# A change to a kernel

A Trainium2 kernel in raw Bass. Each change is traced through the code before it is run; then its result is given, and at the end why.

## The inputs

The reference program's inputs, by name, type and shape:

~~~text
x: float32 [4, 1024, 512]
ctx_768: float32 [4, 2048, 384]
mask_BxS_bf1: bool [4, 1024]
mask_BxS2_bf1: bool [4, 2048]
L0_attn_Wq: float32 [512, 512]
L0_attn_bq: float32 [512]
L0_attn_Wk: float32 [512, 512]
L0_attn_bk: float32 [512]
L0_attn_Wv: float32 [512, 512]
L0_attn_bv: float32 [512]
L0_attn_Wo: float32 [512, 512]
L0_attn_bo: float32 [512]
L0_xattn_Wq: float32 [512, 128]
L0_xattn_Wk: float32 [384, 128]
L0_xattn_Wv: float32 [384, 512]
L0_xattn_W_film_in: float32 [512, 1024]
L0_xattn_b_film_in: float32 [1024]
L0_xattn_W_film_out: float32 [512, 1024]
L0_xattn_b_film_out: float32 [1024]
L0_xattn_g_norm_in: float32 [512]
L0_xattn_b_norm_in: float32 [512]
L0_xattn_g_norm_out: float32 [512]
L0_xattn_b_norm_out: float32 [512]
L0_xattn_g_ffn: float32 [512]
L0_xattn_b_ffn: float32 [512]
L0_xattn_W1: float32 [512, 2048]
L0_xattn_b1: float32 [2048]
L0_xattn_W2: float32 [2048, 512]
L0_xattn_b2: float32 [512]
L0_xattn_log_dt: float32 [512]
L0_xattn_A_re: float32 [512, 64]
L0_xattn_A_im: float32 [512, 64]
L0_xattn_C_re: float32 [512, 64]
L0_xattn_C_im: float32 [512, 64]
L0_xattn_D_skip: float32 [512]
L0_xattn_mod_gate: float32 []
L0_ffn_W_exp: float32 [512, 2048]
L0_ffn_b_exp: float32 [2048]
L0_ffn_up_weights: float32 [11, 1024, 2, 2]
L0_ffn_up_bias: float32 [2048]
L0_ffn_down_weights: float32 [11, 1024, 2, 2]
L0_ffn_W_con: float32 [2048, 512]
L0_ffn_b_con: float32 [512]
L0_ffn_down_bias: float32 [512]
~~~

## The kernel

This version passes the check below. Parts that the changes do not touch are left out, as marked.

~~~python
import math
from contextlib import ExitStack
import numpy as np
import concourse.bass as bass
from concourse import mybir
F32 = mybir.dt.float32
F32R = mybir.dt.float32r
BF16 = mybir.dt.bfloat16
U8 = mybir.dt.uint8
ALU = mybir.AluOpType
ACT = mybir.ActivationFunctionType
AX = mybir.AxisListType
P = 128
B, S, D = 4, 1024, 512
DC = D // P
TILES = B * S // P
TPB = S // P
S2, DV = 2048, 384
VC = DV // P
GC = S2 // P
HEADS, DH = 4, 32
HID = 2048
HC = HID // P
TOPK = 32
# ... lines 25 to 31 stand in the diff
        self.nc, self.ctx, self.name, self.sems = nc, ctx, name, []
    def sb(self, name, shape, dt=F32):
        return self.ctx.enter_context(self.nc.sbuf_tensor(f"{self.name}_{name}", shape, dt))
    def psum(self, name, shape, dt=F32):
        return self.ctx.enter_context(self.nc.psum_tensor(f"{self.name}_{name}", shape, dt))
    def sem(self, name):
        self.sems.append(self.ctx.enter_context(self.nc.semaphore(f"{self.name}_{name}")))
        return self.sems[-1]
    def clear(self):
        with self.nc.Block() as block:
            @block.gpsimd
            def _(pool):
                for s in self.sems:
                    pool.sem_clear(s)
def rows(ap, start, n):
    return ap[bass.ds(start, n)]
def mm3(pe, out, w_hi, w_lo, m_hi, m_lo, start, stop):
    pe.matmul(out, w_hi, m_lo, start=start, stop=False)
    pe.matmul(out, w_lo, m_hi, start=False, stop=False)
    return pe.matmul(out, w_hi, m_hi, start=False, stop=stop)
def stage_taps(nc, A, tap_rows, taps_out):
    R = 32
    ROUND = 12582912.0
    LEVELS = 10
    TURN_1 = 6.28125
    TURN_2 = 0.0019350051879882812
    TURN_3 = 2.0 * math.pi - TURN_1 - TURN_2
    G = 16
    with ExitStack() as ctx:
        st = Stage(nc, ctx, "tp")
        sb, psum, sem = st.sb, st.psum, st.sem
        ident = sb("ident", [P, P])
        ldt = sb("ldt", [P, 1])
        dsk = sb("dsk", [P, DC])
        par = sb("par", [P, 4, NST])
        dt = sb("dt", [P, 3])
        dt_bits = sb("dt_bits", [P, 1], mybir.dt.int32)
        z = sb("z", [P, 6, LEVELS, NST])
        z_bits = sb("z_bits", [P, LEVELS, NST], mybir.dt.int32)
        lam = sb("lam", [P, LEVELS // 2, 2, NST])
        big = sb("big", [P, 5, 2, NST])
        w = sb("w", [P, 12, NST])
        ones = sb("ones", [P, NST])
        tab = [sb(f"tab{i}", [P, R, 2, NST]) for i in range(2)]
        tmp = [sb(f"tmp{i}", [P, 2, R // 2, NST]) for i in range(2)]
        tabT = [sb(f"tabT{i}", [P, R, P]) for i in range(2)]
        krow = sb("krow", [R, P, R])
        kd = sb("kd", [P, S])
        kT = sb("kT", [P, 2, P])
        ps_t = psum("ps_t", [P, 2, 4, P])
        ps_k = psum("ps_k", [R, 2, G, R])
        ps_o = psum("ps_o", [P, 2, 512])
        s_id = sem("identity")
        s_ld = sem("loaded")
        s_dsk = sem("skip_loaded")
        s_pow = sem("powers")
        s_tab = [sem(f"table{i}") for i in range(2)]
        s_tr = sem("transposed")
# ... lines 90 to 98 left out
        def grow(eng, table, t, power, n):
            for k in range(n.bit_length() - 1):
# ... lines 101 to 104 left out
                for part, (x, y, op) in enumerate(((pr, pi, ALU.subtract), (pi, pr, ALU.add))):
# ... lines 106 to 110 left out
        with nc.Block() as block:
# ... lines 112 to 190 left out
            def _(dve):
# ... lines 192 to 225 left out
                for c in range(DC):
# ... lines 227 to 254 left out
                    half = LEVELS // 2
                    if c >= 1:
                        dve.wait_ge(s_tab[1], c)
                    tt(lam[:, :, 0, :], X[:, 0:half], CO[:, 0:half], ALU.mult)
                    tt(lam[:, :, 1, :], X[:, 0:half], SI[:, 0:half], ALU.mult)
                    tt(big[:, :, 0, :], X[:, half:], CO[:, half:], ALU.mult)
                    dve.scalar_tensor_tensor(out=big[:, :, 1, :], in0=X[:, half:], scalar=-1.0, in1=SI[:, half:],
# ... lines 262 to 268 left out
                    tt(W[7], W[5], W[6], ALU.subtract)
# ... lines 270 to 284 left out
                    tt(W[5], W[5], W[6], ALU.subtract)
# ... lines 286 to 303 left out
        sb, psum, sem = st.sb, st.psum, st.sem
# ... lines 305 to 531 left out
def stage_attention(nc, A, x1_out, qt_out):
    SLOTS = 4
    with ExitStack() as ctx:
        st = Stage(nc, ctx, "at")
        sb, psum, sem = st.sb, st.psum, st.sem
# ... lines 537 to 633 left out
        with nc.Block() as block:
# ... lines 635 to 669 left out
            def _(pe):
# ... lines 671 to 728 left out
                def scores(b, j):
                    k, i = j % 2, b * TPB + j
                    pe.wait_ge(s_tc, i + 1)
                    pe.wait_ge(s_sc, i)
                    for c in range(DC):
                        last = pe.matmul(ps_s[:, 0:2 * P], tT[:, c, :], xT[:, k, c, :], start=(c == 0), stop=(c == DC - 1))
                    last.then_inc(s_s, 1)
# ... lines 736 to 741 left out
                def cross_q(i):
                    pe.wait_ge(s_x1Tc, i + 1)
                    pe.wait_ge(s_crow, min(i + 3, TILES) if isinstance(i, int) else i + 3)
# ... lines 745 to 748 left out
                def tile(b, j, first, last):
# ... lines 750 to 768 left out
                    if not last:
                        scores(*after(b, j, 1))
                        if not (isinstance(b, int) and i + 2 >= TILES):
# ... lines 772 to 779 left out
                scores(0, 0)
                x_turned(0, 1)
                batches(pe, tile)
                x1_turned(TILES - 1, 1)
                cross_q(TILES - 1)
            @block.scalar
            def _(act):
# ... lines 787 to 807 left out
                def scores_copied(i, k):
                    act.wait_ge(s_s, i + 1)
                    act.wait_ge(s_crow, i + 1)
                    act.activation(sc[:, k, :], ps_s[:, 0:2 * P], ACT.Identity, bias=crow[:, k, :], scale=SCALE).then_inc(s_sc, 1)
                def exponentials(i, k):
                    act.wait_ge(s_mx, i + 1)
                    act.wait_ge(s_att, i)
                    act.activation(p1[:, :], sc[:, k, 64:64 + P], ACT.Exp, bias=mx[:, k, 0:1], accum_out=den[:, k, 0:1])
                    act.activation(p2[0:64, :], sc[0:64, k, 0:P], ACT.Exp, bias=mx[0:64, k, 1:2], accum_out=den[0:64, k, 1:2])
                    act.activation(p2[64:128, :], sc[64:128, k, P:2 * P], ACT.Exp, bias=mx[64:128, k, 1:2],
                                   accum_out=den[64:128, k, 1:2]).then_inc(s_p, 1)
# ... lines 819 to 831 left out
                def tile(b, j, first, last):
# ... lines 833 to 843 left out
                    if not last:
                        scores_copied(i + 1, 1 - k)
                        if not (isinstance(b, int) and i + 2 >= TILES):
                            x_copied(i + 2, k)
                        exponentials(i + 1, 1 - k)
# ... lines 849 to 853 left out
                exponentials(0, 0)
                batches(act, tile)
                x1_copied(TILES - 1)
                q_hi(TILES - 1, 1, TILES // 2 - 1)
                store(TILES - 1, 1)
                for k in range(2):
                    act.wait_ge(s_st[k], 16 * TILES // 2)
                    act.wait_ge(s_sq[k], 32 * TILES // 2)
            @block.vector
            def _(dve):
# ... lines 864 to 880 left out
                def queries_copied(i, k):
                    dve.wait_ge(s_t, i + 1)
                    dve.wait_ge(s_s, i)
                    dve.tensor_scalar(crow[:, k, :], ps_c[:, 0:1], bqk[:, 0:1], SCALE, ALU.add, ALU.mult).then_inc(s_crow, 1)
# ... lines 885 to 910 left out
                def q_lo(i, k):
                    dve.wait_ge(s_qh, i + 1)
                    dve.tensor_tensor(qhl[:, k, 1, :], ps_c[:, P:2 * P], qhl[:, k, 0, :].bitcast(F32), ALU.subtract)\
                       .then_inc(s_ql, 1)
                def tile(b, j, first, last):
# ... lines 916 to 934 left out
                    dve.tensor_scalar(x1[:, k, :], res[:, :], mv[:, 0:1], rstd[:, 0:1], ALU.subtract, ALU.mult)\
# ... lines 936 to 939 left out
                q_lo(TILES - 1, 1)
        st.clear()
def stage_keys(nc, A, kt_out, km_out):
    GROUPS = B * S2 // 512
    with ExitStack() as ctx:
        st = Stage(nc, ctx, "ky")
        sb, psum, sem = st.sb, st.psum, st.sem
# ... lines 947 to 968 left out
        with nc.Block() as block:
# ... lines 970 to 1005 left out
                    if not first:
                        pe.wait_ge(s_lo, g - 1)
                    for c in range(VC):
                        last = pe.matmul(ps_k[:, k, :], wk[:, c, :], cT[:, k, c, :], start=(c == 0), stop=(c == VC - 1))
                    last.then_inc(s_k, 1)
                turn(0, 0, 1)
                turn(1, 1, 1)
                project(0, 0, first=True)
                with pe.Fori(1, GROUPS // 2) as j:
                    turn(2 * j, 0, j + 1)
                    project(2 * j - 1, 1)
                    turn(2 * j + 1, 1, j + 1)
                    project(2 * j, 0)
                project(GROUPS - 1, 1)
            @block.scalar
            def _(act):
                def copies(g, k):
                    if not (isinstance(g, int) and g < 2):
                        act.wait_ge(s_k, g - 1)
                    for c in range(VC):
                        act.wait_ge(s_t, VC * g + c + 1)
                        act.activation(cT[:, k, c, :], ps_t[:, c, :], ACT.Copy).then_inc(s_tc, 1)
                def hi(g, k, stores):
                    act.wait_ge(s_k, g + 1)
                    act.wait_ge(s_st[k], 16 * stores)
                    act.activation(khl[:, k, 0, :], ps_k[:, k, :], ACT.Copy).then_inc(s_hi, 1)
                def store(g, k):
                    act.wait_ge(s_lo, g + 1)
                    act.dma_start(kt_out[:, :, bass.ds(g * 512, 512)].rearrange("h p g -> p h g"),
                                  khl[:, k, :, :].bitcast(F32)).then_inc(s_st[k], 16)
                copies(0, 0)
                copies(1, 1)
                hi(0, 0, 0)
                with act.Fori(1, GROUPS // 2) as j:
                    copies(2 * j, 0)
                    store(2 * j - 2, 0)
                    hi(2 * j - 1, 1, j - 1)
                    copies(2 * j + 1, 1)
                    store(2 * j - 1, 1)
                    hi(2 * j, 0, j)
                store(GROUPS - 2, 0)
                hi(GROUPS - 1, 1, GROUPS // 2 - 1)
                store(GROUPS - 1, 1)
                for k in range(2):
                    act.wait_ge(s_st[k], 16 * GROUPS // 2)
            @block.vector
            def _(dve):
                dve.wait_ge(s_ms, 16)
                dve.tensor_scalar(mask[:, :], mask_u8[:, :], BIG, -BIG, ALU.mult, ALU.add).then_inc(s_mask, 1)
                with dve.Fori(0, GROUPS // 2) as j:
                    for k in range(2):
                        dve.wait_ge(s_hi, 2 * j + k + 1)
                        dve.tensor_tensor(khl[:, k, 1, :], ps_k[:, k, :], khl[:, k, 0, :].bitcast(F32), ALU.subtract).then_inc(s_lo, 1)
        st.clear()
def stage_cross(nc, A, qt_in, kt_in, km_in, ac_out):
    SEGS = 32
    SEG = S2 // SEGS
    KEEP = 3
# ... lines 1064 to 1069 stand in the diff
        sb, psum, sem = st.sb, st.psum, st.sem
        ident = sb("ident", [P, P])
        raw = sb("raw", [P, 2, 2, DV])
        ctx_hl = sb("ctx_hl", [P, 2, GC, DV], F32R)
        ks = sb("ks", [P, HEADS, S2], F32R)
        qs = sb("qs", [P, 2, HEADS, P], F32R)
        ones = sb("ones", [P, 1])
        s_buf = sb("s_buf", [P, 2, HEADS, S2])
        prob = sb("prob", [P, 2, S2])
        cand = sb("cand", [P, HEADS, 2 * BACK])
        cand_b = sb("cand_b", [P, HEADS, NW])
        top = sb("top", [P, 2, HEADS, TOPK])
# ... lines 1082 to 1087 stand in the diff
        rec = sb("rec", [P, HEADS])
        diag = sb("diag", [P, HEADS, P])
        a32 = sb("a32", [P, 2, 4, P])
        aT = sb("aT", [P, 2, GC, P], F32R)
        ac = sb("ac", [P, 2, DV])
        ps_s = psum("ps_s", [P, 4, 512])
        ps_t = psum("ps_t", [P, 2, 4, P])
        ps_ac = psum("ps_ac", [P, DV])
        ps_f = psum("ps_f", [1, HEADS])
        s_const = sem("constants")
        s_raw = [sem(f"raw_loaded{k}") for k in range(2)]
        s_chi = sem("ctx_hi")
        s_clo = sem("ctx_lo")
        s_ks = [sem(f"k_stacked{h}") for h in range(HEADS)]
        s_qs = [sem(f"q_stacked{k}") for k in range(2)]
        s_s = sem("scores_done")
        s_sc = sem("scores_copied")
        s_cand = sem("row_flags_done")
        s_f = sem("flags_summed")
        s_chk = sem("tops_final")
        s_den = sem("denominator")
# ... lines 1109 to 1114 stand in the diff
        s_a32 = sem("attn_copied")
        s_ac = sem("mix_done")
        s_acc_c = sem("mix_copied")
        s_st = [sem(f"mix_stored{k}") for k in range(2)]
        with nc.Block() as block:
            @block.sync
            def _(sp):
                def keys(b, h):
                    if b >= 1:
                        sp.wait_ge(s_s, HEADS * (TPB * b - 1) + h + 1)
                    for q in range(3):
                        sp.dma_start(ks[32 * q:32 * q + 32, h, :].bitcast(F32),
                                     kt_in[q % 2][h * DH:(h + 1) * DH, b * S2:(b + 1) * S2]).then_inc(s_ks[h], 16)
                    sp.dma_start(ks[96:97, h, :].bitcast(F32), km_in[b:b + 1, :]).then_inc(s_ks[h], 16)
                def queries(t):
                    if t >= 2:
                        sp.wait_ge(s_s, HEADS * (t - 1))
                    for q in range(3):
                        sp.dma_start(qs[32 * q:32 * q + 32, t % 2, :, :].bitcast(F32),
                                     qt_in[q // 2].rearrange("(h e) t -> e h t", e=DH)[:, :, t * P:(t + 1) * P]
                                     ).then_inc(s_qs[t % 2], 16)
                def context(b, g):
                    i = 8 * b + g
                    if i >= 2:
                        sp.wait_ge(s_clo, i - 1)
                    sp.dma_start(raw[:, g % 2, :, :],
                                 A["ctx_768"][b][g * 256:(g + 1) * 256, :].rearrange("(n p) v -> p n v", p=P)
                                 ).then_inc(s_raw[g % 2], 16)
                def store(t):
                    sp.wait_ge(s_acc_c, t + 1)
                    sp.dma_start(rows(ac_out, t * P, P), ac[:, t % 2, :]).then_inc(s_st[t % 2], 16)
                sp.wait_ge(s_const, 3)
                queries(0)
                for h in range(HEADS):
                    keys(0, h)
                queries(1)
                context(0, 0)
                context(0, 1)
                for t in range(TILES):
                    b = t // TPB
                    if t + 2 < TILES:
                        queries(t + 2)
                    if t % TPB == TPB - 2 and b + 1 < B:
                        for h in range(HEADS):
                            keys(b + 1, h)
                        context(b + 1, 0)
                        context(b + 1, 1)
                    if t % TPB == 0:
                        for g in range(2, 8):
                            context(b, g)
                    if t >= 1:
                        store(t - 1)
                store(TILES - 1)
                for k in range(2):
                    sp.wait_ge(s_st[k], 16 * TILES // 2)
            @block.gpsimd
            def _(pool):
                pool.memset(ks[96:128, :, :].bitcast(F32), 0.0)
                pool.memset(qs[96:128, :, :, :].bitcast(F32), 1.0)
                pool.drain().then_inc(s_const, 1)
                pool.memset(ident[:, :], 0.0)
                pool.drain()
                pool.affine_select(out=ident[:, :], in_=ident[:, :], compare_op=ALU.not_equal, fill=1.0,
                                   base=0, pattern=[[-1, P]], channel_multiplier=1).then_inc(s_const, 1)
                pool.memset(ones[:, :], 1.0).then_inc(s_const, 1)
                def lo(t, g):
                    pool.wait_ge(s_a32, 4 * t + g + 1)
                    pool.tensor_tensor(aT[:, 1, 4 * g:4 * g + 4, :], a32[:, g % 2, :, :],
                                       aT[:, 0, 4 * g:4 * g + 4, :].bitcast(F32), ALU.subtract).then_inc(s_aTl, 1)
                def context_lo(b, g):
# ... lines 1185 to 1194 stand in the diff
                    lo(t, 0)
                    lo(t, 1)
                    if t % TPB == 0:
                        for g in range(4, 8):
                            context_lo(t // TPB, g)
                lo(TILES - 1, 2)
                lo(TILES - 1, 3)
            @block.tensor
            def _(pe):
                pe.wait_ge(s_const, 3)
                def scores(t, h):
                    n = HEADS * t + h
                    if h == 0:
                        pe.wait_ge(s_qs[t % 2], 48 * (t // 2 + 1))
                    if t % TPB == 0:
                        pe.wait_ge(s_ks[h], 64 * (t // TPB + 1))
                    if n >= 1:
                        pe.wait_ge(s_sc, n)
                    for c in range(4):
                        last = pe.matmul(ps_s[:, c, :], qs[:, t % 2, h, :], ks[:, h, c * 512:(c + 1) * 512], start=True, stop=True)
                    last.then_inc(s_s, 1)
                def sum_flags(t):
                    pe.wait_ge(s_cand, t + 1)
                    if t >= 1:
# ... lines 1219 to 1226 stand in the diff
                            pe.wait_ge(s_a32, 4 * t + 2 * half)
                    for c in range(8):
                        k0 = half * HALF + c * P
                        last = pe.matmul(ps_t[:, c // 4, c % 4, :], s_buf[:, t % 2, h, k0:k0 + P], diag[:, h, :],
                                         start=(h == 0 and c % 4 == 0), stop=(h == HEADS - 1), skip_group_check=True)
                    last.then_inc(s_dg, 1)
                def mix(t):
                    pe.wait_ge(s_aTl, 4 * t + 4)
                    if t % TPB == 0:
                        pe.wait_ge(s_clo, 8 * (t // TPB + 1))
                    if t >= 1:
                        pe.wait_ge(s_acc_c, t)
                    for c in range(GC):
                        last = mm3(pe, ps_ac[:, :], aT[:, 0, c, :], aT[:, 1, c, :],
                                   ctx_hl[:, 0, c, :], ctx_hl[:, 1, c, :], start=(c == 0), stop=(c == GC - 1))
                    last.then_inc(s_ac, 1)
                for h in range(HEADS):
                    scores(0, h)
                scores(1, 0)
                for t in range(TILES):
                    sum_flags(t)
# ... lines 1248 to 1259 stand in the diff
                        scores(t + 2, 0)
                    for h in range(HEADS):
                        turn(t, 1, h)
                mix(TILES - 1)
            @block.scalar
            def _(act):
                def copy(t, h):
                    n = HEADS * t + h
                    act.wait_ge(s_s, n + 1)
                    if t >= 2:
                        act.wait_ge(s_dg, 8 * (t - 2) + 4 + h + 1)
                    act.activation(s_buf[:, t % 2, h, :], ps_s[:, :, :].rearrange("p c n -> p (c n)"), ACT.Copy).then_inc(s_sc, 1)
                def denominators(t):
                    act.wait_ge(s_chk, t + 1)
# ... lines 1274 to 1284 stand in the diff
                        act.wait_ge(s_ac, t)
                    act.activation(aT[:, 0, 4 * g:4 * g + 4, :], ps_t[:, g % 2, :, :], ACT.Copy).then_inc(s_aTh, 1)
                    if 4 * t + g >= 2:
                        act.wait_ge(s_aTl, 4 * t + g - 1)
                    act.activation(a32[:, g % 2, :, :], ps_t[:, g % 2, :, :], ACT.Copy).then_inc(s_a32, 1)
                def mixed(t):
                    act.wait_ge(s_ac, t + 1)
                    if t >= 2:
                        act.wait_ge(s_st[t % 2], 16 * (t // 2))
                    act.activation(ac[:, t % 2, :], ps_ac[:, :], ACT.Copy, scale=1.0 / HEADS).then_inc(s_acc_c, 1)
                def context_hi(b, g):
                    act.wait_ge(s_raw[g % 2], 16 * (4 * b + g // 2 + 1))
                    if b >= 1:
                        act.wait_ge(s_ac, b * TPB)
                    act.activation(ctx_hl[:, 0, 2 * g:2 * g + 2, :], raw[:, g % 2, :, :], ACT.Copy).then_inc(s_chi, 1)
                for h in range(HEADS):
                    copy(0, h)
                copy(1, 0)
                for t in range(TILES):
                    if t + 1 < TILES:
                        copy(t + 1, 1)
# ... lines 1306 to 1322 stand in the diff
                    hi(t, 0)
                    hi(t, 1)
                    if t + 2 < TILES:
                        copy(t + 2, 0)
                    if t % TPB == 0:
                        for g in range(4, 8):
                            context_hi(t // TPB, g)
                hi(TILES - 1, 2)
                hi(TILES - 1, 3)
                mixed(TILES - 1)
            @block.vector
            def _(dve):
                dve.memset(cand[:, :, :], 0.0)
                dve.memset(f_weight[:, 0, :], 1.0)
                dve.memset(f_weight[:, 1, :], 0.0)
                dve.drain()
                dve.memset(f_weight[:, 0, 7:8], 2.0)
                dve.memset(f_weight[:, 1, NW - SEGS:NW], 1.0)
                dve.drain()
                ranks = [cand[:, h, 8:NC].rearrange("p (r g) -> p r g", g=SEGS) for h in range(HEADS)]
                junk = cand_b[:, :, :].rearrange("p h n -> p (h n)").bitcast(BF16).rearrange("p (h a x) -> p h a x", h=HEADS, a=2)
                def scan(t, h, first, last):
                    if first == 0:
                        dve.wait_ge(s_sc, HEADS * t + h + 1)
                    for g in range(first, last):
                        dve.max(out=ranks[h][:, :, g], in_=s_buf[:, t % 2, h, g * SEG:(g + 1) * SEG])
                def rank(t):
                    k = t % 2
                    dve.drain()
                    for h in range(HEADS):
                        dve.max(out=cand[:, h, 0:8], in_=cand[:, h, NW:NC])
                    dve.drain()
                    src = cand[:, :, 0:NW]
                    for r in range(TOPK // 8):
                        for h in range(HEADS):
                            dve.max(out=top[:, k, h, 8 * r:8 * r + 8], in_=src[:, h, :])
                        dve.drain()
                        if r < TOPK // 8 - 1:
                            for h in range(HEADS):
                                dve.match_replace(out=cand_b[:, h, :], in_to_replace=top[:, k, h, 8 * r:8 * r + 8],
                                                  in_values=src[:, h, :], imm_value=TAKEN)
                            dve.drain()
                        src = cand_b[:, :, :]
                    for h in range(HEADS):
                        dve.scalar_tensor_tensor(out=junk[:, h, :, :],
# ... lines 1368 to 1374 stand in the diff
                    left = prob[:, 0, :]
                    doubts = [dve.value_load(flag_i[0:1, h:h + 1], min_val=0, max_val=P * NW * 4) for h in range(HEADS)]
                    for h in range(HEADS):
                        with dve.If(doubts[h] > P * TOPK):
                            src = s_buf[:, k, h, :]
                            for r in range(TOPK // 8):
                                dve.max(out=top[:, k, h, 8 * r:8 * r + 8], in_=src)
                                dve.drain()
                                dve.match_replace(out=left, in_to_replace=top[:, k, h, 8 * r:8 * r + 8], in_values=src,
                                                  imm_value=TAKEN)
                                dve.drain()
                                src = left
                            dve.tensor_scalar(left, left, 0.5 * TAKEN, -2.0 * BIG, ALU.is_ge, ALU.mult)
# ... lines 1388 to 1398 stand in the diff
                    dve.reciprocal(rec[:, :], den[:, :])
                    dve.drain()
                    if t >= 1:
                        dve.wait_ge(s_dg, 8 * t)
                    for h in range(HEADS):
                        dve.tensor_scalar(diag[:, h, :], ident[:, :], rec[:, h:h + 1], None, ALU.mult)
                    dve.drain().then_inc(s_diag, 1)
                for t in range(-1, TILES):
                    more = t + 1 < TILES
                    if more:
                        scan(t + 1, 0, 0, 16)
                    if t >= 0:
                        dve.wait_ge(s_f, t + 1)
                        dve.tensor_copy(flag_i[:, :], ps_f[:, :])
                        dve.drain()
                    if more:
                        scan(t + 1, 0, 16, SEGS)
                    if t >= 0:
                        settle(t)
                    if more:
# ... lines 1419 to 1433 stand in the diff
    NF = 4
    SLOTS = 4
    with ExitStack() as ctx:
        st = Stage(nc, ctx, "fi")
        sb, psum, sem = st.sb, st.psum, st.sem
        ident = sb("ident", [P, P])
        neghalf = sb("neghalf", [P, 1])
        gate = sb("gate", [P, 1])
        wv = sb("wv", [P, VC, D])
        wvT = sb("wvT", [P, DC, DV])
        wfilm = sb("wfilm", [P, DC, 2 * D])
        wf = sb("wf", [P, 2, VC, NF, D], F32R)
        bf = sb("bf", [P, NF, D])
        g_in = sb("g_in", [P, D])
        b_in = sb("b_in", [P, D])
        x1 = sb("x1", [P, SLOTS, D])
        ac = sb("ac", [P, SLOTS, DV])
        mask_u8 = sb("mask_u8", [P, SLOTS, 1], U8)
        mask = sb("mask", [P, SLOTS, 1])
        aT = sb("aT", [P, 2, 2, VC, P], F32R)
        stats = sb("stats", [P, 6])
        mv = sb("mv", [P, 2])
        rstd = sb("rstd", [P, 1])
        xn = sb("xn", [P, SLOTS, D])
        mod = sb("mod", [P, 2, NF, D])
        ps_t = psum("ps_t", [P, 2, 512])
        ps_f = psum("ps_f", [P, NF, D])
        ps_w = psum("ps_w", [P, 2, 512])
        s_const = sem("constants")
        s_ld = sem("weights_loaded")
        s_lo_ = sem("film_out_loaded")
        s_wT = sem("wv_transposed")
        s_wTc = sem("wv_transposed_copied")
        s_fold = sem("folded")
        s_foh = sem("folded_hi")
        s_fol = sem("folded_lo")
        s_in = [sem(f"tile_loaded{k}") for k in range(SLOTS)]
        s_t = sem("ac_transposed")
        s_th = sem("ac_hi")
        s_tl = sem("ac_lo")
        s_f = sem("film_done")
        s_fr = sem("film_read")
        s_var = sem("variance")
        s_rstd = sem("rstd")
        s_xn = sem("normalised")
        s_x = sem("input_done")
        s_st = [sem(f"stored{k}") for k in range(2)]
        def bcast(name, n, off=0):
            return A[name].rearrange("(o n) -> o n", o=1)[:, off:off + n].broadcast_to([P, n])
        def tiles(eng, tile):
            for k in range(SLOTS):
                tile(k, 0, k, k == 0, False)
            with eng.Fori(1, TILES // SLOTS - 1) as j:
                for k in range(SLOTS):
                    tile(SLOTS * j + k, j, k, False, False)
            for k in range(SLOTS):
                tile(TILES - SLOTS + k, TILES // SLOTS - 1, k, False, k == SLOTS - 1)
        with nc.Block() as block:
# ... lines 1492 to 1528 left out
            def _(pe):
# ... lines 1530 to 1539 left out
                for half in range(2):
                    if half:
# ... lines 1542 to 1575 left out
            def _(act):
# ... lines 1577 to 1581 left out
                for f in range(NF):
                    for c in range(VC):
                        act.wait_ge(s_fold, n + 1)
                        act.activation(wf[:, 0, c, f, :], ps_w[:, n % 2, :], ACT.Identity, scale=gate[:, 0:1]).then_inc(s_foh, 1)
# ... lines 1586 to 1606 left out
                def tile(t, j, k, first, last):
                    if not (isinstance(t, int) and t + 2 >= TILES):
# ... lines 1609 to 1617 left out
                store(TILES - 1, SLOTS - 1)
                for k in range(2):
                    act.wait_ge(s_st[k], 48 * TILES // 2)
            @block.vector
            def _(dve):
# ... lines 1623 to 1629 left out
                for f in range(NF):
                    for c in range(VC):
                        dve.wait_ge(s_foh, n + 1)
                        dve.scalar_tensor_tensor(out=wf[:, 1, c, f, :], in0=ps_w[:, n % 2, :], scalar=gate[:, 0:1],
                                                 in1=wf[:, 0, c, f, :].bitcast(F32), op0=ALU.mult, op1=ALU.subtract).then_inc(s_fol, 1)
                        n += 1
                def split(t, k):
                    dve.wait_ge(s_th, t + 1)
                    dve.tensor_tensor(aT[:, k, 1, :, :].rearrange("p c q -> p (c q)"), ps_t[:, k, 0:DV],
                                      aT[:, k, 0, :, :].rearrange("p c q -> p (c q)").bitcast(F32), ALU.subtract).then_inc(s_tl, 1)
# ... lines 1640 to 1647 left out
                def norm(t, k):
                    dve.wait_ge(s_rstd, t + 1)
                    dve.tensor_scalar(xn[:, k, :], x1[:, k, :], mv[:, 0:1], rstd[:, 0:1], ALU.subtract, ALU.mult).then_inc(s_xn, 1)
# ... lines 1651 to 1670 left out
def conv_constants():
    t = np.arange(S // 2)[:, None] + 0.5
    fwd, tw = [], []
    for par in range(2):
# ... lines 1675 to 1677 left out
        half = np.pi * m[0] / (2 * S)
        tw.append([(np.cos(half) + np.sin(half)) / 2, (np.cos(half) - np.sin(half)) / 2])
# ... lines 1680 to 1682 left out
    return {"dft": fwd.astype(np.float32), "idft": inv.astype(np.float32).copy(), "twiddle": tw.astype(np.float32)}
# ... lines 1684 to 1689 left out
def stage_dft(nc, A, xin, taps, y_out):
# ... lines 1691 to 1693 left out
    with ExitStack() as ctx:
        st = Stage(nc, ctx, "df")
        sb, psum, sem = st.sb, st.psum, st.sem
# ... lines 1697 to 1723 left out
        with nc.Block() as block:
# ... lines 1725 to 1741 left out
            def _(pool):
                make_exchange(pool, flip, s_const)
                def sequence(b, last):
                    for q in range(MC):
# ... lines 1746 to 1749 left out
                        pool.tensor_tensor(yo[:, k, 1, :], prod[:, k, 2, :], prod[:, k, 3, :], ALU.subtract)
# ... lines 1751 to 1814 left out
            def _(dve):
                for n in range(4):
                    dve.wait_ge(s_mh, n + 1)
                    dve.tensor_tensor(mats[:, 1, n // 2, n % 2, :, :], raw[:, n % 2, :, :],
                                      mats[:, 0, n // 2, n % 2, :, :].bitcast(F32), ALU.subtract).then_inc(s_ml, 1)
                def fold(n):
# ... lines 1821 to 1824 left out
                    dve.tensor_tensor(uvf[:, 1, :, :], raw[:, 0, :, :], ps_rev[:, :, :], ALU.subtract)
                    dve.drain().then_inc(s_uv, 1)
                def split(n):
                    for i in range(2):
                        dve.wait_ge(s_hi, 2 * n + i + 1)
                        dve.tensor_tensor(uv[:, i, 1, :, :], uvf[:, i, :, :], uv[:, i, 0, :, :].bitcast(F32), ALU.subtract).then_inc(s_lo, 1)
# ... lines 1831 to 1833 left out
                for q in range(MC):
# ... lines 1835 to 1843 left out
                    dve.scalar_tensor_tensor(out=ks[:, q, :], in0=ps[:, k, 0, :], scalar=tw[:, 1, q:q + 1], in1=prod[:, k, 1, :],
                                             op0=ALU.mult, op1=ALU.subtract)
# ... lines 1846 to 1865 left out
def stage_idft(nc, A, y_in, conv_out):
    TC = S // 2 // P
    MC = S // P
    with ExitStack() as ctx:
        st = Stage(nc, ctx, "id")
        sb, psum, sem = st.sb, st.psum, st.sem
# ... lines 1872 to 1900 left out
        with nc.Block() as block:
# ... lines 1902 to 1984 left out
            def _(dve):
                for n in range(4):
                    dve.wait_ge(s_mh, n + 1)
                    dve.tensor_tensor(mats[:, 1, n // 2, n % 2, :, :], mraw[:, n % 2, :, :],
                                      mats[:, 0, n // 2, n % 2, :, :].bitcast(F32), ALU.subtract).then_inc(s_ml, 1)
                def lo(b):
                    for q in range(MC):
                        dve.wait_ge(s_hi, MC * b + q + 1)
                        dve.tensor_tensor(y[:, q, 1, :, :], raw[:, q % 2, :, :], y[:, q, 0, :, :].bitcast(F32), ALU.subtract)\
                           .then_inc(s_lo, 1)
                def batch(b, first, last):
                    for t in range(TC):
# ... lines 1997 to 2004 left out
                        dve.tensor_tensor(out[:, k, 1, :], a_sb[:, k, :], ps[:, k, 1, :], ALU.subtract)
# ... lines 2006 to 2009 left out
def stage_mlp(nc, name, modulated, W_up, b_up, W_down, down_biases, x_in, out, g_ffn=None, b_ffn=None,
# ... lines 2011 to 2017 left out
    with ExitStack() as ctx:
        st = Stage(nc, ctx, name)
        sb, psum, sem = st.sb, st.psum, st.sem
# ... lines 2021 to 2082 left out
        with nc.Block() as block:
# ... lines 2084 to 2122 left out
            def _(pool):
# ... lines 2124 to 2140 left out
                def bias(g, slot, q):
# ... lines 2142 to 2156 left out
                for q in range(Q):
# ... lines 2158 to 2160 left out
                    bias(0, 0, q)
                def group(g, slot, first, last):
                    for n in range(HC):
                        pool.wait_ge(s_gh, HC * g + n + 1)
                        lo, hi = act_hl[:, n % 2, 1, :], act_hl[:, n % 2, 0, :]
                        pool.tensor_tensor(lo, g32[:, :], hi.bitcast(F32), ALU.subtract).then_inc(s_gl, 1)
# ... lines 2167 to 2174 left out
                        if not last:
# ... lines 2176 to 2179 left out
                            if phase == 1 and q >= 1 and q <= Q:
                                bias(g + 1, 1 - slot, q - 1)
# ... lines 2182 to 2249 left out
            def _(act):
# ... lines 2251 to 2271 left out
                for m in range(PIECES):
                    raw = xt[:, 1, m % Q, :]
                    act.wait_ge(s_raw[m % Q], 16 * (m // Q + 1))
                    if m < PIECES // 2:
                        c, q = m // Q, m % Q
                        act.activation(w1[:, 0, c, q * D:(q + 1) * D], raw, ACT.Identity,
                                       scale=gf[:, c:c + 1] if modulated else 1.0).then_inc(s_whi, 1)
# ... lines 2279 to 2285 left out
                def group(g, slot, first, last):
                    for n in range(HC):
                        act.wait_ge(s_m1, HC * g + n + 1)
                        act.wait_ge(s_gl, HC * g + n)
                        act.activation(g32[:, :], ps_h[:, n % 2, :], ACT.Gelu,
                                       bias=b1[:, n:n + 1]).then_inc(s_g, 1)
# ... lines 2292 to 2304 left out
                for k in range(2):
                    act.wait_ge(s_st[k], 16 * TILES // 2)
            @block.vector
            def _(dve):
# ... lines 2309 to 2322 left out
                def norm_p(g, slot, q):
                    i = Q * g + q
                    dve.wait_ge(s_tr, i)
                    if modulated:
                        dve.wait_ge(s_rstd["p"], i + 1)
                        dve.tensor_scalar(h[:, :], xt[:, slot, q, :], mv["p"][:, 0:1], rstd["p"][:, 0:1],
                                          ALU.subtract, ALU.mult).then_inc(s_h, 1)
# ... lines 2330 to 2332 left out
                def lo(g, slot, q):
                    dve.wait_ge(s_hi, Q * g + q + 1)
                    dve.tensor_tensor(hT[:, slot, 1, :, q * P:(q + 1) * P], ps_t[:, q % 2, :].rearrange("p (c t) -> p c t", c=DC),
                                      hT[:, slot, 0, :, q * P:(q + 1) * P].bitcast(F32), ALU.subtract).then_inc(s_hT, 1)
# ... lines 2337 to 2342 left out
                def norm_e(g, slot, q):
# ... lines 2344 to 2346 left out
                    dve.tensor_scalar(e[:, q % 2, :], xt[:, slot, q, :], mv["e"][:, 0:1], rstd["e"][:, 0:1],
                                      ALU.subtract, ALU.mult).then_inc(s_n1, 1)
# ... lines 2349 to 2351 left out
                def norm_f(g, q):
                    dve.wait_ge(s_rstd["f"], Q * g + q + 1)
                    dve.tensor_scalar(e[:, q % 2, :], e[:, q % 2, :], mv["f"][:, 0:1], rstd["f"][:, 0:1],
                                      ALU.subtract, ALU.mult).then_inc(s_n2, 1)
                for m in range(PIECES):
                    raw = xt[:, 1, m % Q, :]
                    dve.wait_ge(s_whi, m + 1)
                    if m < PIECES // 2 and modulated:
                        c, q = m // Q, m % Q
                        dve.scalar_tensor_tensor(out=w1[:, 1, c, q * D:(q + 1) * D], in0=raw, scalar=gf[:, c:c + 1],
                                                 in1=w1[:, 0, c, q * D:(q + 1) * D].bitcast(F32), op0=ALU.mult,
                                                 op1=ALU.subtract).then_inc(s_wlo, 1)
                    else:
# ... lines 2365 to 2369 left out
                        dve.tensor_tensor(w_lo, raw, w_hi.bitcast(F32), ALU.subtract).then_inc(s_wlo, 1)
# ... lines 2371 to 2470 left out
~~~

## The check

Each version is built for the chip and then run in the instruction-level simulator with its race detector on. The run must end, and the outputs must be finite and agree with the reference within bounds. A version can fail by a data race, a semaphore race, a deadlock, NaN or inf, wrong values, a read of memory that it has not written, or a refusal by the build. The simulator fills memory that was never written with NaN and refuses most reads of bytes that still belong to an earlier tile.

## Change 1, to the kernel above

~~~diff
--- before.py
+++ after.py
@@ -25,7 +25,7 @@
 NST = 64
 EPS = 1e-5
 SCALE = 1.0 / math.sqrt(32.0)
-BIG = 1.0e30
+BIG = 2.0 ** 60
 TAKEN = -3.0e38
 class Stage:
     def __init__(self, nc, ctx, name):
@@ -1064,6 +1064,9 @@
     NW = 8 + KEEP * SEGS
     NC = 8 + 8 * SEGS
     BACK = NC - NW
+    STEEP = 2.0 ** 64
+    TINY = 2.0 ** -30
+    HUGE = 2.0 ** 30
     HALF = S2 // 2
     with ExitStack() as ctx:
         st = Stage(nc, ctx, "xa")
@@ -1082,6 +1085,8 @@
         f_weight = sb("f_weight", [P, 2, NW])
         flag = sb("flag", [P, 2, HEADS])
         flag_i = sb("flag_i", [1, HEADS], mybir.dt.int32)
+        square = sb("square", [P, 2])
+        cut = sb("cut", [P, 2])
         nmax = sb("nmax", [P, 2, HEADS])
         e_top = sb("e_top", [P, HEADS, TOPK])
         den = sb("den", [P, HEADS])
@@ -1109,6 +1114,8 @@
         s_diag = sem("diagonals_done")
         s_exp = sem("exponentials_done")
         s_sel = sem("selected")
+        s_below = sem("distances_done")
+        s_off = sem("others_lowered")
         s_dg = sem("head_turned")
         s_aTh = sem("attn_hi")
         s_aTl = sem("attn_lo")
@@ -1185,10 +1192,15 @@
                     pool.wait_ge(s_chi, 8 * b + g + 1)
                     pool.tensor_tensor(ctx_hl[:, 1, 2 * g:2 * g + 2, :], raw[:, g % 2, :, :],
                                        ctx_hl[:, 0, 2 * g:2 * g + 2, :].bitcast(F32), ALU.subtract).then_inc(s_clo, 1)
+                def lower(t, h):
+                    pool.wait_ge(s_below, 2 * t + h + 1)
+                    pool.tensor_tensor(s_buf[:, t % 2, h, :], s_buf[:, t % 2, h, :], prob[:, h, :], ALU.subtract).then_inc(s_off, 1)
                 for t in range(TILES):
                     if t >= 1:
                         lo(t - 1, 2)
                         lo(t - 1, 3)
+                    lower(t, 0)
+                    lower(t, 1)
                     if t % TPB == 0:
                         for g in range(4):
                             context_lo(t // TPB, g)
@@ -1219,8 +1231,10 @@
                         pe.wait_ge(s_chk, t)
                     pe.matmul(ps_f[:, :], ones[:, :], flag[:, t % 2, :], start=True, stop=True).then_inc(s_f, 1)
                 def turn(t, half, h):
-                    if half == 0:
-                        pe.wait_ge(s_sel, HEADS * t + h + 1)
+                    if half == 0 and h < 2:
+                        pe.wait_ge(s_exp, HEADS * t + 2 * h + 1)
+                    if half == 0 and h >= 2:
+                        pe.wait_ge(s_sel, 2 * t + h - 1)
                     if h == 0:
                         pe.wait_ge(s_diag, t + 1)
                         if 4 * t + 2 * half >= 1:
@@ -1248,12 +1262,11 @@
                     if t + 1 < TILES:
                         scores(t + 1, 1)
                         scores(t + 1, 2)
+                        scores(t + 1, 3)
                     if t >= 1:
                         mix(t - 1)
                     turn(t, 0, 0)
                     turn(t, 0, 1)
-                    if t + 1 < TILES:
-                        scores(t + 1, 3)
                     turn(t, 0, 2)
                     turn(t, 0, 3)
                     if t + 2 < TILES:
@@ -1274,11 +1287,20 @@
                     for h in range(HEADS):
                         act.activation(e_top[:, h, :], top[:, t % 2, h, :], ACT.Exp, bias=nmax[:, t % 2, h:h + 1], scale=SCALE,
                                        accum_out=den[:, h:h + 1]).then_inc(s_den, 1)
+                def below(t, h):
+                    if t >= 1:
+                        act.wait_ge(s_sel, 2 * (t - 1) + h + 1)
+                    act.activation(prob[:, h, :], s_buf[:, t % 2, h, :], ACT.Relu, bias=cut[:, h:h + 1],
+                                   scale=-STEEP).then_inc(s_below, 1)
                 def exponentials(t, h):
-                    if t >= 1 or h >= 2:
-                        act.wait_ge(s_sel, HEADS * t + h - 1)
-                    act.activation(prob[:, h % 2, :], s_buf[:, t % 2, h, :], ACT.Exp, bias=nmax[:, t % 2, h:h + 1],
-                                   scale=SCALE).then_inc(s_exp, 1)
+                    if h < 2:
+                        act.wait_ge(s_off, 2 * t + h + 1)
+                        act.activation(s_buf[:, t % 2, h, :], s_buf[:, t % 2, h, :], ACT.Exp, bias=nmax[:, t % 2, h:h + 1],
+                                       scale=SCALE).then_inc(s_exp, 1)
+                    else:
+                        act.wait_ge(s_off, 2 * t + h - 1)
+                        act.activation(prob[:, h - 2, :], s_buf[:, t % 2, h, :], ACT.Exp, bias=nmax[:, t % 2, h:h + 1],
+                                       scale=SCALE).then_inc(s_exp, 1)
                 def hi(t, g):
                     act.wait_ge(s_dg, 8 * t + 4 * (g // 2) + 4)
                     if t >= 1:
@@ -1306,17 +1328,19 @@
                     if t >= 1:
                         hi(t - 1, 2)
                         hi(t - 1, 3)
-                    denominators(t)
-                    exponentials(t, 0)
-                    exponentials(t, 1)
                     if t + 1 < TILES:
                         copy(t + 1, 2)
+                    denominators(t)
+                    below(t, 0)
+                    if t + 1 < TILES:
+                        copy(t + 1, 3)
+                    below(t, 1)
+                    exponentials(t, 0)
                     exponentials(t, 2)
+                    exponentials(t, 1)
                     exponentials(t, 3)
                     if t >= 1:
                         mixed(t - 1)
-                    if t + 1 < TILES:
-                        copy(t + 1, 3)
                     if t % TPB == 0:
                         for g in range(4):
                             context_hi(t // TPB, g)
@@ -1368,7 +1392,14 @@
                                                  in0=cand[:, h, :].rearrange("p (a x) -> p a x", a=2)[:, :, 0:NW],
                                                  scalar=top[:, k, h, TOPK - 1:TOPK], in1=f_weight[:, :, :],
                                                  op0=ALU.is_ge, op1=ALU.mult, accum_out=flag[:, k, h:h + 1])
+                    dve.tensor_tensor(square[:, :], top[:, k, 0:2, TOPK - 1], top[:, k, 0:2, TOPK - 1], ALU.mult)
                     dve.tensor_scalar(nmax[:, k, :], top[:, k, :, 0], -SCALE, None, ALU.mult)
+                    dve.drain()
+                    dve.scalar_tensor_tensor(out=flag[:, k, 0:2], in0=square[:, :], scalar=TINY * TINY, in1=flag[:, k, 0:2],
+                                             op0=ALU.is_lt, op1=ALU.add)
+                    dve.drain()
+                    dve.scalar_tensor_tensor(out=flag[:, k, 0:2], in0=square[:, :], scalar=HUGE * HUGE, in1=flag[:, k, 0:2],
+                                             op0=ALU.is_gt, op1=ALU.add)
                     dve.drain().then_inc(s_cand, 1)
                 def settle(t):
                     k = t % 2
@@ -1388,11 +1419,14 @@
                             dve.drain()
                             dve.tensor_tensor(s_buf[:, k, h, :], s_buf[:, k, h, :], left, ALU.add)
                             dve.drain()
+                    if t >= 1:
+                        dve.wait_ge(s_below, 2 * t)
+                    dve.tensor_scalar(cut[:, :], top[:, k, 0:2, TOPK - 1], STEEP, None, ALU.mult)
                     dve.drain().then_inc(s_chk, 1)
                 def select(t, h):
-                    dve.wait_ge(s_exp, HEADS * t + h + 1)
+                    dve.wait_ge(s_exp, HEADS * t + (2 if h == 2 else 4))
                     dve.scalar_tensor_tensor(out=s_buf[:, t % 2, h, :], in0=s_buf[:, t % 2, h, :],
-                                             scalar=top[:, t % 2, h, TOPK - 1:TOPK], in1=prob[:, h % 2, :],
+                                             scalar=top[:, t % 2, h, TOPK - 1:TOPK], in1=prob[:, h - 2, :],
                                              op0=ALU.is_ge, op1=ALU.mult).then_inc(s_sel, 1)
                 def diagonals(t):
                     dve.wait_ge(s_den, HEADS * (t + 1))
@@ -1419,15 +1453,13 @@
                         scan(t + 1, 1, 0, SEGS)
                     if t >= 0:
                         diagonals(t)
-                        select(t, 0)
-                        select(t, 1)
                     if more:
                         scan(t + 1, 2, 0, SEGS)
+                        scan(t + 1, 3, 0, SEGS)
                     if t >= 0:
                         select(t, 2)
                         select(t, 3)
                     if more:
-                        scan(t + 1, 3, 0, SEGS)
                         rank(t + 1)
         st.clear()
 def stage_film(nc, A, x1_in, ac_in, xin_out, so_out, sh_out):
~~~

### Trace

1. Hunks in order.
 - `BIG` becomes 2^60. This reaches the key mask, `settle`, and any unprinted use.
 - New constants `STEEP`, `TINY`, `HUGE`.
 - New SBUF tensors `square`, `cut`, each [P, 2] fp32.
 - New semaphores `s_below`, `s_off`.
 - Pool gains `lower` for heads 0 and 1, on `s_buf` and `prob`.
 - PE `turn` waits on `s_exp` or `s_sel`; `scores(t + 1, 3)` moves before `mix`.
 - ACT gains `below`; `exponentials` works in place for h < 2, and its order becomes 0, 2, 1, 3. Copies 2 and 3 move earlier.
 - DVE `rank` adds flag terms, `settle` writes `cut`, and `select` serves heads 2 and 3 only, after scan 3.

2. Space. Per partition, the large tensors are ident 512, raw 6144, ctx_hl 49152, ks 32768, qs 4096, s_buf 65536, prob 16384. That makes 174592. With NW = 104, NC = 264 and BACK = 160, cand is 5120, cand_b 1664, top 1024, f_weight 832, giving 183232. Then e_top 512, diag 2048, a32 4096, aT 16384 and ac 3072 give 209344. The small ones (ones, flag, flag_i, nmax, den, rec) add about 120 bytes, and the new pair 16. The sum is near 209480 against about 208 KiB. Even 32-byte rounding of the small tensors stays below.

3. Do the `s_exp` counts name the right heads? The order 0, 2, 1, 3 gives values 4t+1, 4t+2, 4t+3, 4t+4. `turn` h = 0 waits for 4t+1 and h = 1 for `HEADS * t + 2 * h + 1` = 4t+3. `select` h = 2 waits for 4t+2 and h = 3 for 4t+4. At t = 0 these are 1, 3, 2, 4, and at t = 31 they are 125, 127, 126, 128. All agree.

4. `s_sel` now rises twice a tile. `turn` waits for 2t+h-1, which is 2t+1 for head 2 and 2t+2 for head 3. `below(t, h)` waits for 2(t-1)+h+1, so at t = 1, h = 0 it waits for 1, which is `select(0, 2)`, the last reader of `prob[:, 0]`. For h = 1 it waits for 2, the reader of `prob[:, 1]`. No old formula with `HEADS * t` on `s_sel` remains.

5. `prob` hand-offs within a tile: `below` writes slot h, Pool waits `s_below` 2t+h+1 and reads it, then raises `s_off`. `exponentials(t, 2)` overwrites slot 0 after `s_off` 2t+1, and head 3 overwrites slot 1 after 2t+2. Can `settle(t)` clash, as it writes `left = prob[:, 0, :]` on DVE? The previous ACT write of slot 0 was met by `select(t-1, 2)`'s wait on `s_exp`, and ACT had itself waited for `s_off` there, so Pool's read is covered too. The DVE read in `select` precedes `rank(t)` and its drains. The next ACT writer, `below(t, 0)`, follows `denominators(t)`, which waits `s_chk` t+1.

6. `s_buf` for heads 0 and 1. ACT reads in `below`, Pool rewrites after `s_below`, ACT exponentiates in place after `s_off`, PE reads after `s_exp`. The scan of that tile and any repair in `settle` come before `s_chk`. Reuse by `copy(t + 2, h)` waits for `s_dg` 8t+4+h+1, the second-half turn, which lies after the whole chain. Pool's in-place operation names the same partitions in and out, so each Q7 core touches only its own sixteen; both operands are SBUF fp32.

7. `cut`. `settle(t)` writes it after `s_below` 2t, and `below(t-1, 1)` raises exactly 2(t-1)+2 = 2t. ACT reads it after `s_chk`, raised by a drain behind the write. `top` was drained in `rank`, and again after each `dve.max` inside the repair. ACT's readers of `nmax[k]` are finished at `s_exp` 4t+4, which DVE waits for before `rank(t + 2)`.

8. `square` and `flag`. Does an adjacent DVE instruction read an unfinished value? The Trainium skill's VectorE page warns that same-engine read-after-write is not safe unaided. `square` reads `top` after the round's drain; a drain then stands before the first addition into `flag`, another before the second, and a third raises `s_cand`. The accumulator outputs in `flag` also lie before the first of these. Operands start at partition 0.

9. Deadlock, t = 0. PE prologue runs scores 0..3 and (1,0), matched by ACT copies. DVE ranks tile 0; PE sums, then runs scores (1,1), (1,2), (1,3). ACT copies (1,1), (1,2); scores (1,3) needs `s_sc` 7, given by copy (1,2). ACT waits `s_chk` 1 from `settle(0)`, which needs only copy (1,0) and `s_f`. Then `below(0,0)`, copy (1,3), `below(0,1)`; Pool lowers both; four exponentials follow. DVE scans 2 and 3 of tile 1, whose copies need no select of tile 0, then selects. The turns, hi and lo follow.

10. Middle trip t = 8. Pool begins with `lo(7, 2)` and `lo(7, 3)`, fed by ACT's early `hi(7, 2)` and `hi(7, 3)`, which need turns from PE's trip 7. Then `lower(8, ...)`. `mix(7)` waits `s_aTl` 32, already reachable, and stands before turn (8,0,0). ACT's `context_hi(1, 0)` waits `s_ac` 8, from `mix(7)`. SP at its trip 6 loads keys for batch 1 after `s_s` 29 to 32, given by scores of tile 7 in PE's trip 6, now even earlier. `store(5)` after that is needed only by `mixed(7)`. At t = 31 the `t + 1 < TILES` guards drop the copies, scans and scores together. No cycle appears.

11. Numbers. `below` is relu(2^64·(thr − s)). Powers of two make the product and `cut` exact, so s = thr gives 0 and s > thr gives 0. If |thr| ≥ 2^-30, the nearest smaller fp32 is about 2^-54 away, giving 2^10; after SCALE the exponent is about −181, which is zero in fp32. A smaller |thr| makes the square less than 2^-60, adds 1 to the row's flag and trips `doubts[h] > P * TOPK`.

12. Overflow and the mask? A masked score is −2^60, so the distance is at most 2^124. With a masked threshold the square is 2^120, finite, above 2^60, and flagged. Repair adds −2^61 to untaken scores, giving about −3·2^60; scaled, 3·2^124 is still below 2^128, and the distance is 2^125. Exp of such lowered values is 0. In a wholly masked row taken scores equal the maximum and the bias SCALE·2^60 is exactly representable from fp32 SCALE, so exp gives 1.

13. The mask `u8 * BIG - BIG` gives exactly 0 or −2^60. Whether 2^60 is large enough in an unprinted use of `BIG` cannot be read; where it serves as an additive mask, it dwarfs any score. The flag sum stays far below `P * NW * 4` = 53248. Relu sits in every activation set by the Trainium skill's ScalarE page, so Exp loses nothing.

14. Weighing. No fault was found in ordering, counts, space or range. The riskiest new access is ACT's write of `prob[:, h - 2, :]` over data that Pool reads, closed by `act.wait_ge(s_off, 2 * t + h - 1)`. The remaining risk is numerical, in corners of the threshold range. The forecast is a pass.

Verdict before the run: it passes the check (chance of passing: 86 in 100).

### Result

The version passed the check. It also gave the right result on a Trainium2 chip.

## Why change 1 passed

A near version produced NaN or inf:

~~~text
NonfiniteError: dt.float32@xa_s_buf_set:[[16384, 128], [1, 2048]]_scaled_and_biased has 258048 nonfinite elements, 98.4375%
~~~

From that version to this one:

~~~diff
--- before.py
+++ after.py
@@ -26,5 +26,5 @@
 EPS = 1e-5
 SCALE = 1.0 / math.sqrt(32.0)
-BIG = 1.0e30
+BIG = 2.0 ** 60
 TAKEN = -3.0e38
 class Stage:
@@ -1065,6 +1065,6 @@
     NC = 8 + 8 * SEGS
     BACK = NC - NW
-    STEEP = 2.0 ** 96
-    TINY = 2.0 ** -60
+    STEEP = 2.0 ** 64
+    TINY = 2.0 ** -30
     HUGE = 2.0 ** 30
     HALF = S2 // 2
@@ -1422,7 +1422,5 @@
                     if t >= 1:
                         dve.wait_ge(s_below, 2 * t)
-                    dve.tensor_scalar(cut[:, :], top[:, k, 0:2, TOPK - 1], STEEP, -3.0e38, ALU.mult, ALU.max)
-                    dve.drain()
-                    dve.tensor_scalar(cut[:, :], cut[:, :], 3.0e38, None, ALU.min)
+                    dve.tensor_scalar(cut[:, :], top[:, k, 0:2, TOPK - 1], STEEP, None, ALU.mult)
                     dve.drain().then_inc(s_chk, 1)
                 def select(t, h):
~~~

The easiest place to break is the range of the new Relu. `below` computes `scale=-STEEP` times the score plus `cut`, and scores can carry the key mask or `settle`'s extra lowering, both sized by `BIG`.

In the near version a mask of 1.0e30 times 2^96 (about 7.9e28) is about 7.9e58, far above fp32's 3.4e38. The message names `scaled_and_biased` on `xa_s_buf` over [128, 2048]. Its 258048 elements are 2016 of 2048 per row, all but `TOPK` = 32. Masked keys, if exactly 32 keys were left unmasked, or the repair's untaken keys would give that count, and the message does not tell them apart. The clamps on `cut` in that version bounded only the bias, not the scaled score.

Here `BIG = 2.0 ** 60` and `STEEP = 2.0 ** 64` keep a masked product at 2^124. A masked score lowered again by `-2.0 * BIG` reaches 3·2^124, below 2^128, so `cut` needs no clamp. Neither move alone to these values would do: 2^60 · 2^96 and 1.0e30 · 2^64 each overflow (arithmetic, not run).

The smaller slope needs `TINY` = 2^-30. At that threshold the next lower fp32 is 2^-54 away and still gets distance 2^10. Smaller thresholds are flagged for repair. The finite-value rule comes from the check and the message; the sizes come from the code.

The trace in hindsight. The forecast was right. Step 12 decided it: it carried the masked and the repaired score through the scale, 2^124 and 3·2^124, the very product that overflowed in the near version. Step 11 supports the other end of the range.

Step 10 has two slips. It says `s_s` 29 to 32 are "given by scores of tile 7 in PE's trip 6"; `scores(t + 2, 0)` gives 29 in trip 5, and only 30 to 32 come in trip 6. It says `store(5)` "is needed only by `mixed(7)`"; later `mixed` waits on `s_st[1]` and SP's closing wait also count it. Neither changes the order found.

Step 13 left any unprinted use of `BIG` open; the pass leaves no fault from one for the tested inputs.

To carry over. When masked scores are multiplied by a steep scale inside an activation, multiply the largest mask, including any repair added to it, by that scale and compare with fp32's limit; clamping the bias alone does not bound the sum.
